# Software-pipelining the Vector engine's ranking and placing work in the source-sort tile loop, with finer counting of the `selected` semaphore

A Trainium2 kernel in raw Bass, reviewed for correctness before it was run.

## The reference

~~~python
import numpy as np
import jax
import jax.numpy as jnp
def _softmax(x, axis=-1):
    return jax.nn.softmax(x, axis=axis)
def _gelu(x):
    return jax.nn.gelu(x, approximate=True)
def _silu(x):
    return jax.nn.silu(x)
def _sigmoid(x):
    return jax.nn.sigmoid(x)
def _layernorm(x, axis=-1, eps=1e-05):
    m = jnp.mean(x, axis=axis, keepdims=True)
    v = jnp.var(x, axis=axis, keepdims=True)
    return (x - m) / jnp.sqrt(v + eps)
def _scatter_add(tgt, idx, src, axis=0):
    return tgt.at[idx].add(src)
def _segment_sum(src, seg, n):
    return jax.ops.segment_sum(src, seg, n)
kernel_name = 'mk_gnn_resnorm_d4_gnn_r8_39497f'
def setup_inputs(seed: int=0):
    np.random.seed(seed)
    _w = jnp.asarray
    def _rec_inputs():
        import jax
        import jax.numpy as jnp
        _gk = jax.random.key(seed)
        x = -0.000202 + 1 * jax.random.normal(jax.random.fold_in(_gk, 1), (12500, 64), jnp.float32)
        src = jax.random.randint(jax.random.fold_in(_gk, 2), (200000,), 0, 12500, jnp.int32)
        dst = jax.random.randint(jax.random.fold_in(_gk, 3), (200000,), 0, 12500, jnp.int32)
        _o = jnp.argsort(dst, stable=True)
        src = src[_o]
        dst = dst[_o]
        edge_attr_16 = 0.000196303 + 1.00016 * jax.random.normal(jax.random.fold_in(_gk, 12), (200000, 16), jnp.float32)
        edge_attr_32 = -5.16925e-05 + 1.00005 * jax.random.normal(jax.random.fold_in(_gk, 13), (200000, 32), jnp.float32)
        edge_weight = jax.random.uniform(jax.random.fold_in(_gk, 15), (200000,), jnp.float32, 0.0, 0.999999)
        return (x, src, dst, edge_attr_16, edge_attr_32, edge_weight)
    x, src, dst, edge_attr_16, edge_attr_32, edge_weight = _rec_inputs()
    def _L0_gnn_setup():
        import jax, jax.numpy as jnp
        import numpy as np
        N_NODES = 12500
        N_EDGES = 200000
        D_FEAT = 64
        key = jax.random.key(seed)
        k1, k2, k3 = jax.random.split(key, 3)
        x = jax.random.normal(k1, (N_NODES, D_FEAT), dtype=jnp.float32)
        edge_index = jax.random.randint(k2, (2, N_EDGES), 0, N_NODES, dtype=jnp.int64)
        edge_attr = jax.random.uniform(k3, (N_EDGES,), dtype=jnp.float32)
        return {'x': x, 'edge_index': edge_index, 'edge_attr': edge_attr}
    _L0_gnn_all = _L0_gnn_setup()
    _L0_gnn_in = {k: v for k, v in _L0_gnn_all.items() if k in ()}
    del _L0_gnn_all
    def _L1_gnn_setup():
        import jax, jax.numpy as jnp
        import numpy as np
        N_NODES = 12500
        N_EDGES = 400000
        EDGE_OUT = 32
        HID = 128
        NODE_OUT = 64
        N_GRAPHS = 16
        key = jax.random.key(seed)
        ks = jax.random.split(key, 9)
        x = jax.random.normal(ks[0], (N_NODES, 64), dtype=jnp.float32)
        edge_index = jax.random.randint(ks[1], (2, N_EDGES), 0, N_NODES, dtype=jnp.int64)
        edge_attr = jax.random.normal(ks[2], (N_EDGES, EDGE_OUT), dtype=jnp.float32)
        u = jax.random.normal(ks[3], (N_GRAPHS, 1), dtype=jnp.float32)
        batch = jnp.sort(jax.random.randint(ks[4], (N_NODES,), 0, N_GRAPHS, dtype=jnp.int64))
        d_in = 3 * EDGE_OUT + 1
        W1 = jax.random.normal(ks[5], (d_in, HID), dtype=jnp.float32) / np.sqrt(d_in)
        b1 = jnp.zeros((HID,), dtype=jnp.float32)
        W2 = jax.random.normal(ks[6], (HID, NODE_OUT), dtype=jnp.float32) / np.sqrt(HID)
        b2 = jnp.zeros((NODE_OUT,), dtype=jnp.float32)
        return {'x': x, 'edge_index': edge_index, 'edge_attr': edge_attr, 'u': u, 'batch': batch, 'W1': W1, 'b1': b1, 'W2': W2, 'b2': b2}
    _L1_gnn_all = _L1_gnn_setup()
    _L1_gnn_in = {k: v for k, v in _L1_gnn_all.items() if k in ('u', 'W1', 'b1', 'W2', 'b2')}
    del _L1_gnn_all
    def _L2_gnn_setup():
        import jax, jax.numpy as jnp
        import numpy as np
        N_NODES = 12500
        def gcn_conv(x, edge_index, W, b, num_nodes):
            src = jnp.concatenate([edge_index[0], jnp.arange(num_nodes, dtype=edge_index.dtype)])
            dst = jnp.concatenate([edge_index[1], jnp.arange(num_nodes, dtype=edge_index.dtype)])
            deg = jax.ops.segment_sum(jnp.ones_like(dst, dtype=x.dtype), dst, num_segments=num_nodes)
            dinv = jnp.where(deg > 0, jax.lax.rsqrt(deg), 0.0)
            norm = dinv[src] * dinv[dst]
            h = x @ W
            msg = h[src] * norm[:, None]
            out = jax.ops.segment_sum(msg, dst, num_segments=num_nodes)
            return out + b
        key = jax.random.key(seed)
        k1, k2, k3, k4, k5, k6 = jax.random.split(key, 6)
        d_in, d_hid, d_out = (64, 64, 64)
        x = jax.random.normal(k1, (N_NODES, d_in), dtype=jnp.float32)
        edge_index = jax.random.randint(k2, (2, 125000), 0, N_NODES, dtype=jnp.int64)
        W1 = jax.random.normal(k3, (d_in, d_hid), dtype=jnp.float32) / np.sqrt(d_in)
        b1 = jnp.zeros((d_hid,), dtype=jnp.float32)
        W2 = jax.random.normal(k4, (d_hid, d_out), dtype=jnp.float32) / np.sqrt(d_hid)
        b2 = jnp.zeros((d_out,), dtype=jnp.float32)
        return {'x': x, 'edge_index': edge_index, 'W1': W1, 'b1': b1, 'W2': W2, 'b2': b2}
    _L2_gnn_all = _L2_gnn_setup()
    _L2_gnn_in = {k: v for k, v in _L2_gnn_all.items() if k in ('W1', 'b1', 'W2', 'b2')}
    del _L2_gnn_all
    def _L3_gnn_setup():
        import jax, jax.numpy as jnp
        import numpy as np
        N, E = (12500, 200000)
        IN_DIM, OUT_DIM, EDGE_DIM, H = (64, 64, 16, 4)
        HD = OUT_DIM // H
        NEG_SLOPE = 0.2
        EPS_SOFTMAX = 1e-08
        EPS_LN = 1e-05
        key = jax.random.key(seed)
        ks = jax.random.split(key, 8)
        return {'x': jax.random.normal(ks[0], (N, IN_DIM), jnp.float32), 'edge_index': jax.random.randint(ks[1], (2, E), 0, N, jnp.int64 if jax.config.jax_enable_x64 else jnp.int32), 'edge_attr': jax.random.normal(ks[2], (E, EDGE_DIM), jnp.float32), 'W_node': jax.random.normal(ks[3], (IN_DIM, OUT_DIM), jnp.float32) / np.sqrt(IN_DIM), 'W_edge': jax.random.normal(ks[4], (EDGE_DIM, H), jnp.float32) / np.sqrt(EDGE_DIM), 'attn_src': jax.random.normal(ks[5], (H, HD), jnp.float32), 'attn_dst': jax.random.normal(ks[6], (H, HD), jnp.float32), 'ln_gamma': jnp.ones((OUT_DIM,), jnp.float32), 'ln_beta': jnp.zeros((OUT_DIM,), jnp.float32)}
    _L3_gnn_all = _L3_gnn_setup()
    _L3_gnn_in = {k: v for k, v in _L3_gnn_all.items() if k in ('W_node', 'W_edge', 'attn_src', 'attn_dst', 'ln_gamma', 'ln_beta')}
    del _L3_gnn_all
    return {'x': x, 'src': src, 'dst': dst, 'edge_attr_16': edge_attr_16, 'edge_attr_32': edge_attr_32, 'edge_weight': edge_weight, 'L1_gnn_u': _L1_gnn_in['u'], 'L1_gnn_W1': _L1_gnn_in['W1'], 'L1_gnn_b1': _L1_gnn_in['b1'], 'L1_gnn_W2': _L1_gnn_in['W2'], 'L1_gnn_b2': _L1_gnn_in['b2'], 'L2_gnn_W1': _L2_gnn_in['W1'], 'L2_gnn_b1': _L2_gnn_in['b1'], 'L2_gnn_W2': _L2_gnn_in['W2'], 'L2_gnn_b2': _L2_gnn_in['b2'], 'L3_gnn_W_node': _L3_gnn_in['W_node'], 'L3_gnn_W_edge': _L3_gnn_in['W_edge'], 'L3_gnn_attn_src': _L3_gnn_in['attn_src'], 'L3_gnn_attn_dst': _L3_gnn_in['attn_dst'], 'L3_gnn_ln_gamma': _L3_gnn_in['ln_gamma'], 'L3_gnn_ln_beta': _L3_gnn_in['ln_beta']}
def reference(x, src, dst, edge_attr_16, edge_attr_32, edge_weight, L1_gnn_u, L1_gnn_W1, L1_gnn_b1, L1_gnn_W2, L1_gnn_b2, L2_gnn_W1, L2_gnn_b1, L2_gnn_W2, L2_gnn_b2, L3_gnn_W_node, L3_gnn_W_edge, L3_gnn_attn_src, L3_gnn_attn_dst, L3_gnn_ln_gamma, L3_gnn_ln_beta):
    import jax
    import jax.numpy as jnp
    def _L0_gnn_ref(x, edge_index, edge_attr):
        import jax, jax.numpy as jnp
        import numpy as np
        N_NODES = 12500
        N_EDGES = 200000
        D_FEAT = 64
        row, col = (edge_index[0], edge_index[1])
        B = jnp.exp(-edge_attr)
        msgs = B[:, None] * x[col]
        out = jax.ops.segment_sum(msgs, row, num_segments=N_NODES)
        return out
    def _L1_gnn_ref(x, edge_index, edge_attr, u, batch, W1, b1, W2, b2):
        import jax, jax.numpy as jnp
        import numpy as np
        N_NODES = 12500
        N_EDGES = 400000
        EDGE_OUT = 32
        HID = 128
        NODE_OUT = 64
        N_GRAPHS = 16
        N = x.shape[0]
        row = edge_index[0]
        seg_sum = jax.ops.segment_sum(edge_attr, row, num_segments=N)
        seg_max = jax.ops.segment_max(edge_attr, row, num_segments=N)
        cnt = jax.ops.segment_sum(jnp.ones((edge_attr.shape[0], 1), edge_attr.dtype), row, num_segments=N)
        seg_mean = seg_sum / jnp.maximum(cnt, 1.0)
        seg_max = jnp.where(cnt > 0, seg_max, 0.0)
        h = jnp.concatenate([seg_sum, seg_max, seg_mean, u[batch]], axis=1)
        h = jax.nn.relu(h @ W1 + b1)
        return h @ W2 + b2
    def _L2_gnn_ref(x, edge_index, W1, b1, W2, b2):
        import jax, jax.numpy as jnp
        import numpy as np
        N_NODES = 12500
        def gcn_conv(x, edge_index, W, b, num_nodes):
            src = jnp.concatenate([edge_index[0], jnp.arange(num_nodes, dtype=edge_index.dtype)])
            dst = jnp.concatenate([edge_index[1], jnp.arange(num_nodes, dtype=edge_index.dtype)])
            deg = jax.ops.segment_sum(jnp.ones_like(dst, dtype=x.dtype), dst, num_segments=num_nodes)
            dinv = jnp.where(deg > 0, jax.lax.rsqrt(deg), 0.0)
            norm = dinv[src] * dinv[dst]
            h = x @ W
            msg = h[src] * norm[:, None]
            out = jax.ops.segment_sum(msg, dst, num_segments=num_nodes)
            return out + b
        n = x.shape[0]
        h = jax.nn.relu(gcn_conv(x, edge_index, W1, b1, n))
        out = jax.nn.relu(gcn_conv(h, edge_index, W2, b2, n))
        return out
    def _L3_gnn_ref(x, edge_index, edge_attr, W_node, W_edge, attn_src, attn_dst, ln_gamma, ln_beta):
        import jax, jax.numpy as jnp
        import numpy as np
        N, E = (12500, 200000)
        IN_DIM, OUT_DIM, EDGE_DIM, H = (64, 64, 16, 4)
        HD = OUT_DIM // H
        NEG_SLOPE = 0.2
        EPS_SOFTMAX = 1e-08
        EPS_LN = 1e-05
        n = x.shape[0]
        src, dst = (edge_index[0], edge_index[1])
        h = (x @ W_node).reshape(n, H, HD)
        a_src_node = jnp.einsum('nhd,hd->nh', h, attn_src)
        a_dst_node = jnp.einsum('nhd,hd->nh', h, attn_dst)
        e_score = edge_attr @ W_edge
        attn = a_src_node[src] + a_dst_node[dst] + e_score
        attn = jnp.where(attn >= 0, attn, NEG_SLOPE * attn)
        attn_max = jnp.zeros((n, H), attn.dtype).at[dst].max(attn)
        attn = jnp.exp(attn - attn_max[dst])
        attn_sum = jnp.zeros((n, H), attn.dtype).at[dst].add(attn)
        attn = attn / (attn_sum[dst] + EPS_SOFTMAX)
        msg = h[src] * attn[:, :, None]
        out = jnp.zeros((n, H, HD), h.dtype).at[dst].add(msg).reshape(n, OUT_DIM)
        y = out + h.reshape(n, OUT_DIM)
        mu = jnp.mean(y, axis=-1, keepdims=True)
        var = jnp.mean((y - mu) ** 2, axis=-1, keepdims=True)
        return (y - mu) * jax.lax.rsqrt(var + EPS_LN) * ln_gamma + ln_beta
    edge_index = jnp.stack([src, dst])
    batch0 = jnp.zeros((12500,), jnp.int32)
    x = _layernorm(x + _L0_gnn_ref(x, edge_index, edge_weight), axis=-1)
    x = _layernorm(x + _L1_gnn_ref(x, edge_index, edge_attr_32, L1_gnn_u, batch0, L1_gnn_W1, L1_gnn_b1, L1_gnn_W2, L1_gnn_b2), axis=-1)
    x = _layernorm(x + _L2_gnn_ref(x, edge_index, L2_gnn_W1, L2_gnn_b1, L2_gnn_W2, L2_gnn_b2), axis=-1)
    x = _layernorm(x + _L3_gnn_ref(x, edge_index, edge_attr_16, L3_gnn_W_node, L3_gnn_W_edge, L3_gnn_attn_src, L3_gnn_attn_dst, L3_gnn_ln_gamma, L3_gnn_ln_beta), axis=-1)
    return x
_drawn_inputs = setup_inputs
def setup_inputs(seed=0):
    import zlib
    import numpy as np
    out = dict(_drawn_inputs(seed))
    spreads = {'L1_gnn_b1': (0.0, 0.1),
     'L1_gnn_b2': (0.0, 0.1),
     'L2_gnn_b1': (0.0, 0.1),
     'L2_gnn_b2': (0.0, 0.1),
     'L3_gnn_ln_gamma': (1.0, 0.2),
     'L3_gnn_ln_beta': (0.0, 0.1)}
    factors = {}
    for name, (base, spread) in spreads.items():
        noise = np.random.default_rng([zlib.crc32(name.encode()), seed]).standard_normal(out[name].shape)
        drawn = base * np.exp(spread * noise) if base else spread * noise
        out[name] = jnp.asarray(drawn.astype(out[name].dtype))
    for name, factor in factors.items():
        out[name] = (out[name] * factor).astype(out[name].dtype)
    return out
~~~

## The kernel before

This version passed the check below.

Parts that the change does not touch are left out, as marked.

~~~python
import concourse.bass as bass
from concourse import mybir
from contextlib import ExitStack
P = 128
N_NODES, N_EDGES, D = 12500, 200000, 64
KN = -(-N_NODES // P)
NP = KN * P
J = 16
Q = 4
NB = -(-N_EDGES // (P * 2 * J))
L = NB * 2 * J
EP = P * L
E32, E16, HEADS, HID = 32, 16, 4, 128
HD = D // HEADS
LOW = 128
HIGH = NP // LOW
TW = D + E32 + 1
W01 = D + 2 * E32
W3 = D + HEADS
W3S = D + 2 * HEADS
GT = 7
NG = KN // GT
HUGE = 3.4e38
NOWHERE = float(1 << 22)
f32, bf16, i32 = mybir.dt.float32, mybir.dt.bfloat16, mybir.dt.int32
ALU, ACT, AX = mybir.AluOpType, mybir.ActivationFunctionType, mybir.AxisListType
AT = bass.IndirectOffsetOnAxis
ADDED = {
# ... lines 29 to 34 left out
PASSES, CONVS = ("src", "c1", "c2", "at"), ("c1", "c2", "at")
ORDER = dict.fromkeys(ADDED, PASSES)
# ... lines 37 to 42 left out
def upto(stage, name):
    return ORDER[name].index(stage) * ADDED[name]
def later(i):
    return not isinstance(i, int) or i > 0
def turns(eng, body, n=NB):
    body(0)
    with eng.Fori(1, n) as i:
        body(i)
class Steps:
    def __init__(self, sem, per, base=0):
        self.sem, self.per, self.base = sem, per, base
    def turn(self, i):
        self.i, self.k = i, 0
    def done(self, ins):
        ins.then_inc(self.sem, 1)
        self.k += 1
        return self.k
    def value(self, k):
        return self.i * self.per + (k + self.base)
def bc(ap, n):
    return ap.rearrange("p (a o) -> p a o", o=1).to_broadcast([ap.shape[0], ap.shape[1], n])
def bf(ap, n):
    return ap.rearrange("p (o a) -> p o a", o=1).to_broadcast([ap.shape[0], n, ap.shape[1]])
def program(nc, a, out):
    with ExitStack() as ctx:
        def sb(name, shape, dt=f32):
            return ctx.enter_context(nc.sbuf_tensor(name, shape, dt))
        def ps(name, shape):
            return ctx.enter_context(nc.psum_tensor(name, shape, f32))
        def sem(name):
            return ctx.enter_context(nc.semaphore(name))
        def dram(name, shape, dt=f32):
            return nc.dram_tensor(name, shape, dt, kind="Internal").ap()
# ... lines 76 to 192 left out
        S = {}
# ... lines 194 to 201 left out
        def rows_of(dram_ap, w):
            return dram_ap.rearrange("(p l) w -> p (l w)", p=P)
        def blk(i, h):
            return i * 2 + h
        @block.sync
        def _(sp):
# ... lines 208 to 212 left out
            sp.dma_start(dst_i[1:P, 0:1], dst_v[0:P - 1, L - 1:L], allow_slow_non_contiguous=True).then_inc(s("dst_loaded"), 16)
            sp.dma_start(decay[:, :], a["w"].rearrange("(p l) -> p l", p=P)).then_inc(s("w_loaded"), 16)
            sp.dma_start(x[:, :], a["x"].rearrange("(p k) d -> p (k d)", p=P)).then_inc(s("x_loaded"), 16)
            sp.wait_ge(s("zeros_set"), 1)
# ... lines 217 to 256 left out
            def body(i):
                for h in range(2):
                    if later(i):
                        sp.wait_ge(s(f"scattered{h}"), i * (16 * J))
                    sp.dma_start(rows[h][:, :, D:D + E32], a32_v[:, bass.ds(blk(i, h) * J, J), :])\
                      .then_inc(s(f"a32_in{h}"), 16)
                    if later(i):
                        sp.wait_ge(s("rows_ready"), i * 2 + h - 1)
                    sp.dma_start(cut[f"xs{h}"], rows_of(x_at_start, D)[:, bass.ds(blk(i, h) * (J * D), J * D)])\
                      .then_inc(s(f"xs_in{h}"), 16)
            turns(sp, body)
            for h in range(2):
                sp.wait_ge(s(f"scattered{h}"), 16 * J * NB)
            by_v = rows_of(by_src, TW)
            sp.dma_start(edge_ends[:, 1:2], by_v[:, TW - 1:TW], allow_slow_non_contiguous=True).then_inc(s("edge_ends_in"), 16)
            sp.dma_start(edge_ends[:, 2:3], by_v[:, L * TW - 1:L * TW], allow_slow_non_contiguous=True).then_inc(s("edge_ends_in"), 16)
            sp.dma_start(edge_ends[1:P, 0:1], by_v[0:P - 1, L * TW - 1:L * TW], allow_slow_non_contiguous=True).then_inc(s("edge_ends_in"), 16)
            def body(i):
                for h in range(2):
# ... lines 276 to 325 left out
        def _(pool):
# ... lines 327 to 329 left out
            pool.iota(rowno_i[:, :], pattern=[[0, 1]], base=0, channel_multiplier=1).then_inc(s("iotas"), 1)
            pool.wait_ge(s("zeroed"), 16 * (NB * 2 // 14 + 1))
            pool.wait_ge(s("x_loaded"), 16)
            pool.wait_ge(s("node_index"), 1)
            for k in range(KN):
                pool.indirect_dma_start(out=x_at_start, out_offset=AT(ap=start_i[:, k:k + 1], axis=0),
                                        in_=x[:, k * D:(k + 1) * D], in_offset=None,
                                        bounds_check=EP - 1, oob_is_err=False).then_inc(s("x_scattered"), 16)
            pool.indirect_dma_start(out=first_row[:, :], out_offset=None, in_=a["x"],
                                    in_offset=AT(ap=dst_i[:, 1:2], axis=0)).then_inc(s("first_row_in"), 16)
            def body(i):
                for h in range(2):
                    pool.wait_ge(s("rows_ready"), i * 2 + h + 1)
                    pool.wait_ge(s(f"a32_in{h}"), i * 16 + 16)
                    pool.sem_inc(s("pool_begun"), 1)
                    for k in range(J):
                        pool.indirect_dma_start(out=by_src, out_offset=AT(ap=idx_blk[h][:, k:k + 1], axis=0),
                                                in_=rows[h][:, k, :], in_offset=None)\
                            .then_inc(s(f"scattered{h}"), 16)
            turns(pool, body)
            def node_states(g, w, o):
                for h in range(2):
                    pool.wait_ge(s(f"stored{h}"), upto(g, f"stored{h}") + 16 * NB)
                pool.wait_ge(s("chunk_end"), upto(g, "chunk_end") + 1)
                for k in range(KN):
# ... lines 355 to 358 left out
            for g, w in (("c1", D), ("c2", D), ("at", W3)):
                pool.wait_ge(s("table_out"), upto(g, "table_out") + 32 if g == "at" else 16)
                if g == "at":
                    for k in range(KN):
# ... lines 363 to 369 left out
                def body(i):
                    for h in range(2):
                        pool.wait_ge(s(f"idx{h}"), upto(g, f"idx{h}") + i * 16 + 16)
                        if later(i):
                            pool.wait_ge(s("state"), upto(g, "state") + i * 2 + h - 1)
                        pool.sem_inc(s("pool_begun"), 1)
                        for k in range(J):
                            pool.indirect_dma_start(out=gb[h][:, k * w:(k + 1) * w], out_offset=None,
                                                    in_=table[g], in_offset=AT(ap=idx_blk[h][:, k:k + 1], axis=0))\
                                .then_inc(s(f"gathered{h}"), 16)
                turns(pool, body)
                node_states(g, W3S if g == "at" else D, "dst")
        def rstd(act, n):
            act.wait_ge(s("var"), upto(n, "var") + 1)
# ... lines 384 to 420 left out
        def node_args(n):
            at = KN * W3S + n * KN * HEADS
            return arena_b[:, at:at + KN * HEADS]
        @block.scalar
        def _(act):
            act.wait_ge(s("w_loaded"), 16)
            act.activation(decay[:, :], decay[:, :], ACT.Exp, scale=-1.0).then_inc(s("decay_ready"), 1)
            def turned(g, q):
                act.wait_ge(s("tile_turned"), g + 1)
# ... lines 430 to 454 left out
        def _(pe):
            for n, o in enumerate(("dst", "src")):
                if n == 0:
                    pe.wait_ge(s("consts"), 1)
                else:
                    pe.wait_ge(s("hist_read"), 1)
                pe.matmul(hist, zero_b[:, 0:HIGH], zero_b[:, 0:LOW], start=True, stop=False)
                def body(i):
                    for h in range(2):
                        pe.wait_ge(s("onehots"), upto(o, "onehots") + i * 2 + h + 1)
                        for k in range(J):
                            last = pe.matmul(hist, oh_hi[h][:, :, k], oh_lo[h][:, :, k], start=False, stop=False)
                        last.then_inc(s("onehots_used"), 1)
                turns(pe, body)
                pe.matmul(hist, zero_b[:, 0:HIGH], zero_b[:, 0:LOW], start=False, stop=True)\
                  .then_inc(s("hist_ready"), 1)
                pe.wait_ge(s("row_totals"), n + 1)
                pe.matmul(p_small[0:HIGH, 0:1], after[0:HIGH, 0:HIGH], ends_sb[:, LOW - 1:LOW], start=True,
                          stop=True).then_inc(s("row_offsets"), 1)
                if o == "dst":
                    pe.wait_ge(s("flag"), 1)
                    pe.matmul(p_small[:, 128:256], ones[:, :], diag[:, :], start=True, stop=True)\
                      .then_inc(s("flagrow"), 1)
            pe.wait_ge(s("base_ready"), 1)
            pe.matmul(hist, ident[0:HIGH, 0:HIGH], base[:, :], start=True, stop=True).then_inc(s("hist_added"), 1)
            def turn(h, k):
                q, at = k // Q % 2, slice(k % Q * P, (k % Q + 1) * P)
                turned = pe.matmul(p_hi_t[q][:, at], oh_hi[h][:, :, k], ident_b[:, :], start=True, stop=True)
                for n, w in enumerate(("hi", "lo")):
                    spread = pe.matmul(p_src[q][:, at], digit_blk[w][h][:, k:k + 1].to_broadcast([P, P]),
                                       ident_b[:, :], start=(n == 0), stop=(n == 1))
                if k % Q == Q - 1:
                    turned.then_inc(s("tile_turned"), 1)
                    spread.then_inc(s("src_spread"), 1)
            def body(i):
                for h in range(2):
                    for k in range(J):
                        t = i * (2 * J) + h * J + k
                        g = i * (2 * J // Q) + h * (J // Q) + k // Q
                        pe.wait_ge(s("snap_ready"), t + 1)
                        pe.matmul(hist, oh_hi[h][:, :, k], oh_lo[h][:, :, k], start=False, stop=True,
                                  skip_group_check=True).then_inc(s("hist_added"), 1)
                        if k % Q == 0:
                            pe.wait_ge(s("hi_t_ready"), g + 1)
                            if later(i) or h or k >= 2 * Q:
                                pe.wait_ge(s("selected"), g - 1)
                        at = slice(k % Q * P, (k % Q + 1) * P)
                        last = pe.matmul(p_cnt[k // Q % 2][:, at], hi_t[k // Q % 2][:, at], snap[k % 2],
                                         start=True, stop=True)
                        if k % Q == Q - 1:
                            last.then_inc(s("counted"), 1)
                        nh, nk = (h, k // Q * Q + Q) if k < J - Q else (1 - h, 0)
                        if k % Q == 0:
                            if nk == 0:
                                pe.wait_ge(s("tile_onehots"), i * 2 + h + 2)
                            if later(i) or h or k:
                                pe.wait_ge(s("ranked"), g)
                            turn(nh, nk)
                            turn(nh, nk + 1)
                        if k % Q == 1:
                            turn(nh, nk + 2)
                            turn(nh, nk + 3)
            pe.wait_ge(s("tile_onehots"), 1)
            for k in range(Q):
                turn(0, k)
            turns(pe, body)
            def flagrow_src():
                pe.wait_ge(s("flag"), upto("src", "flag") + 1)
                pe.matmul(p_small[:, 128:256], ones[:, :], diag[:, :], start=True, stop=True)\
                  .then_inc(s("flagrow"), 1)
            def carries(g, w):
                pe.wait_ge(s("chunk_end"), upto(g, "chunk_end") + 1)
                if g == "src":
                    flagrow_src()
                pe.matmul(p_small[0:w, 0:P], chunk_end[:, 0:w], ident[:, :], start=True, stop=True)\
                  .then_inc(s("end_t"), 1)
                if g == "at":
                    pe.matmul(p_small[0:w, 256:384], mrep, ident[:, :], start=True, stop=True)\
                      .then_inc(s("end_t"), 1)
                pe.wait_ge(s("carry_t"), upto(g, "carry_t") + 1)
                pe.matmul(p_small[:, 384:384 + w], chunk_in_t[0:w, 0:P], ident[0:w, 0:w], start=True, stop=True)\
                  .then_inc(s("carry"), 1)
                if g == "at":
                    pe.matmul(p_small[:, 0:w], chunk_max_t[0:w, 0:P], ident[0:w, 0:w], start=True, stop=True)\
                      .then_inc(s("carry"), 1)
                diag7 = diagonals(g)
                def body(i):
                    pe.wait_ge(s("diag"), upto(g, "diag") + i + 1)
                    pe.matmul(bank[1][:, :], ones[:, :], diag7[:, 0:512], start=True, stop=True)
                    pe.matmul(bank[2][:, 0:GT * P - 512], ones[:, :], diag7[:, 512:GT * P], start=True, stop=True)\
                      .then_inc(s("keys"), 1)
# ... lines 546 to 552 left out
            def dense(g, n, w):
                def body(i):
# ... lines 555 to 561 left out
                    if g == "mlp":
# ... lines 563 to 565 left out
                        pe.wait_ge(s("mlp_r"), i * 2 + 2)
                    if later(i):
                        pe.wait_ge(s("out_read"), upto(g, "out_read") + i)
                    for t in range(GT):
                        if g == "mlp":
                            last = pe.matmul(bank[5][:, t * D:(t + 1) * D], work["r"][:, t * P:(t + 1) * P], w[:, :],
                                             start=True, stop=True)
                        else:
                            last = pe.matmul(bank[5][:, t * D:(t + 1) * D], work["t"][0:n, t * P:(t + 1) * P], w[:, :],
                                             start=True, stop=True)
# ... lines 576 to 584 left out
        def _(v):
# ... lines 586 to 595 left out
            link(v.tensor_scalar(rowno_l[:, :], rowno[:, :], float(L), None, ALU.mult))
            link(v.tensor_scalar(ident[:, :], iota[:, :], rowno[:, 0:1], None, ALU.is_equal))
            link(v.tensor_copy(ident_b[:, :], ident[:, :]))
            link(v.tensor_scalar(before[:, :], iota[:, :], rowno[:, 0:1], None, ALU.is_lt))
            link(v.tensor_scalar(after[:, :], iota[:, :], rowno[:, 0:1], None, ALU.is_gt))
            link(v.memset(ones[:, :], 1.0))
            link(v.tensor_copy(iota_lo, bc(iota[:, 0:LOW], J)))
            link(v.tensor_scalar(iota_hi, bc(iota[:, 0:HIGH], J), float(LOW), None, ALU.mult))
            link(v.memset(edge_ends[:, 0:1], -1.0))
            link(v.memset(zero_b[:, :], 0.0))
# ... lines 606 to 610 left out
            for o, ids in (("dst", dst_i[:, 1:L + 1]), ("src", src_i)):
# ... lines 612 to 615 left out
                for w in ("hi", "lo"):
                    link(v.memset(digits[o, w][:, L:L + J], 0.0))
            link(v.memset(src_f[:, L:L + J], 0.0))
            link(v.tensor_copy(src_f[:, 0:L], src_i))
            link(v.tensor_tensor(same_dst[:, :], dst_i[:, 1:L + 1], dst_i[:, 0:L], ALU.is_equal))
            def of_nodes(o):
                link(v.tensor_tensor(has[o][:, :], nend[o][:, :], nstart[o][:, :], ALU.is_gt))
# ... lines 623 to 635 left out
            def of_dst():
# ... lines 637 to 642 left out
                tell("node_index")
                link(v.tensor_tensor(flag[:, :], dst_i[:, 1:2], dst_i[:, L:L + 1], ALU.is_equal))
                link(v.tensor_tensor(flag[:, :], flag[:, :], same_dst[:, 0:1], ALU.mult))
                v.wait_ge(s("bounds_out"), 32)
                link(v.tensor_scalar(diag[:, :], ident[:, :], flag[:, 0:1], None, ALU.mult))
# ... lines 648 to 650 left out
            for n, o in enumerate(("dst", "src")):
                def body(i):
                    for h in range(2):
                        if later(i):
                            v.wait_ge(s("onehots_used"), upto(o, "onehots_used") + i * 2 + h - 1)
                        elif n:
                            v.wait_ge(s("onehots_used"), NB * 2)
                        at = bass.ds(blk(i, h) * J, J)
                        v.tensor_tensor(oh_hi[h], iota_hi, bf(digits[o, "hi"][:, at], HIGH), ALU.is_equal)
                        v.tensor_tensor(oh_lo[h], iota_lo, bf(digits[o, "lo"][:, at], LOW), ALU.is_equal)\
                            .then_inc(s("onehots"), 1)
                turns(v, body)
                v.wait_ge(s("hist_ready"), n + 1)
                if n:
                    v.wait_ge(s("bounds_out"), 32)
                link(v.tensor_copy(hist_sb[:, :], hist))
                tell("hist_read")
                link(v.tensor_tensor_scan(ends_sb[:, :], ones[0:HIGH, 0:LOW], hist_sb[:, :], 0.0, ALU.mult, ALU.add))
                tell("row_totals")
                v.wait_ge(s("row_offsets"), n + 1)
                link(v.tensor_copy(offs_sb[:, :], p_small[0:HIGH, 0:1]))
                link(v.tensor_scalar(ends_sb[:, :], ends_sb[:, :], offs_sb[:, 0:1], None, ALU.add))
                starts = base if o == "src" else diag
                link(v.tensor_tensor(starts[0:HIGH, :], ends_sb[:, :], hist_sb[:, :], ALU.subtract))
                tell("bounds_ready")
                v.wait_ge(s("bounds_in"), 32 * (n + 1))
                of_nodes(o)
                if o == "dst":
                    of_dst()
            tell("base_ready")
            def digits_of(i, h, done):
                at = bass.ds(blk(i, h) * J, J)
                done(v.tensor_copy(digit_blk["hi"][h][:, :], digits["src", "hi"][:, at]))
                done(v.tensor_copy(digit_blk["lo"][h][:, :], digits["src", "lo"][:, at]))
                return done(v.tensor_copy(src_blk[:, h, :], src_f[:, at]))
            def onehots_of(i, h):
                v.tensor_tensor(oh_hi[h], iota_hi, bf(digit_blk["hi"][h][:, :], HIGH), ALU.is_equal)
                v.tensor_tensor(oh_lo[h], iota_lo, bf(digit_blk["lo"][h][:, :], LOW), ALU.is_equal)\
                    .then_inc(s("tile_onehots"), 1)
            v.wait_ge(s("onehots_used"), 2 * NB * 2)
            digits_of(0, 0, link)
            onehots_of(0, 0)
            v.wait_ge(s("decay_ready"), 1)
            v.wait_ge(s("first_row_in"), 16)
            v.wait_ge(s("tile_onehots"), 1)
            c = Steps(s("v_tiles"), 2 * (J + 6))
            def body(i):
                c.turn(i)
                for h in range(2):
                    at = bass.ds(blk(i, h) * J, J)
                    xk = c.done(v.tensor_copy(mask_blk[:, h, :], same_dst[:, at]))
                    v.wait_ge(s(f"xs_in{h}"), i * 16 + 16)
                    for k in range(J):
                        q = k % 2
                        if k:
                            old = xb[h][:, k - 1, :]
                        elif not later(i) and h == 0:
                            old = first_row[:, :]
                        else:
                            old = xb[1 - h][:, J - 1, :]
                        v.wait_ge(c.sem, c.value(xk))
                        xk = c.done(v.scalar_tensor_tensor(out=xb[h][:, k, :], in0=old, scalar=mask_blk[:, h, k:k + 1],
                                                           in1=xs[h][:, k, :], op0=ALU.mult, op1=ALU.add))
                        g = i * (2 * J // Q) + h * (J // Q) + k // Q
                        if k % Q == 0:
                            v.wait_ge(s("src_spread"), g + 1)
                        at4 = slice(k % Q * P, (k % Q + 1) * P)
                        rank = v.scalar_tensor_tensor(out=junk[q], in0=p_src[k // Q % 2][:, at4],
                                                      scalar=src_blk[:, h, k:k + 1], in1=before[:, :],
                                                      op0=ALU.is_equal, op1=ALU.mult,
                                                      accum_out=rank_blk[:, h, k:k + 1])
                        if k % Q == 0:
                            v.wait_ge(s("counted"), g + 1)
                        place = v.scalar_tensor_tensor(out=junk[2 + q], in0=p_cnt[k // Q % 2][:, at4], scalar=1.0,
                                                       in1=oh_lo[h][:, :, k], op0=ALU.mult, op1=ALU.mult,
                                                       accum_out=sel_blk[:, h, k:k + 1])
                        if k % Q == Q - 1:
                            rank.then_inc(s("ranked"), 1)
                            place.then_inc(s("selected"), 1)
                        if k == J // 2:
                            ni, nh = (i, 1) if h == 0 else (i + 1, 0)
                            if later(i) or h:
                                v.wait_ge(s("hist_added"), (i * 2 + h) * J + 1)
                            dk = digits_of(ni, nh, c.done)
                        if k == J // 2 + 1:
                            v.wait_ge(c.sem, c.value(dk))
                            onehots_of(ni, nh)
                    v.wait_ge(s("selected"), (i * 2 + h + 1) * (J // Q))
                    v.wait_ge(c.sem, c.value(xk))
                    if later(i):
                        v.wait_ge(s(f"scattered{h}"), i * (16 * J))
                    c.done(v.tensor_tensor(rows[h][:, :, 0:D], xb[h], bc(decay[:, at], D), ALU.mult))
                    c.done(v.tensor_copy(rows[h][:, :, TW - 1:TW], bc(src_f[:, at], 1)))
                    v.tensor_tensor(idx_blk[h][:, :], rank_blk[:, h, :], sel_blk[:, h, :], ALU.add)\
                        .then_inc(s("rows_ready"), 1)
                assert c.k == c.per, (c.k, c.per)
            turns(v, body)
            v.wait_ge(s("rows_ready"), NB * 2)
            v.wait_ge(s("edge_ends_in"), 48)
            link(v.memset(chunk_end[:, 0:D + E32], 0.0))
            link(v.memset(chunk_end[:, D + E32:W01], -HUGE))
            link(v.tensor_copy(prev_src[:, :], edge_ends[:, 0:1]))
            c2 = Steps(s("v_src"), 2 * (5 + 2 * J - 1))
            WS = D + E32
            def body(i):
                c2.turn(i)
                for h in range(2):
                    v.wait_ge(s(f"tb_in{h}"), i * 16 + 16)
                    if later(i):
                        v.wait_ge(s(f"stored{h}"), upto("src", f"stored{h}") + i * 16)
                    if later(i) or h:
                        v.wait_ge(s("state"), upto("src", "state") + i * 2 + h)
                    ids = tb[h][:, :, TW - 1]
                    c2.done(v.tensor_tensor(mask_blk[:, h, 0:1], tb[h][:, 0, TW - 1:TW], prev_src[:, :], ALU.is_equal))
                    m = c2.done(v.tensor_tensor(mask_blk[:, h, 1:J], ids[:, 1:J], ids[:, 0:J - 1], ALU.is_equal))
                    v.wait_ge(c2.sem, c2.value(m))
                    c2.done(v.tensor_copy(prev_src[:, :], tb[h][:, J - 1, TW - 1:TW]))
                    m = c2.done(v.tensor_scalar(cap_blk[:, h, :], mask_blk[:, h, :], 2.0, -1.0, ALU.mult, ALU.add))
                    v.wait_ge(c2.sem, c2.value(m))
                    xk = mk = c2.done(v.tensor_scalar(cap_blk[:, h, :], cap_blk[:, h, :], HUGE, None, ALU.mult))
                    for k in range(J):
                        new = st[h][:, k * W01:(k + 1) * W01]
                        if k:
                            old = st[h][:, (k - 1) * W01:k * W01]
                        elif not later(i) and h == 0:
                            old = chunk_end[:, :]
                        else:
                            old = st[1 - h][:, (J - 1) * W01:J * W01]
                        v.wait_ge(c2.sem, c2.value(xk))
                        xk = c2.done(v.scalar_tensor_tensor(out=new[:, 0:WS], in0=old[:, 0:WS],
                                                            scalar=mask_blk[:, h, k:k + 1],
                                                            in1=tb[h][:, k, 0:WS], op0=ALU.mult, op1=ALU.add))
                        v.wait_ge(c2.sem, c2.value(mk))
                        ins = v.scalar_tensor_tensor(out=new[:, WS:W01], in0=old[:, WS:W01],
                                                     scalar=cap_blk[:, h, k:k + 1],
                                                     in1=tb[h][:, k, D:WS], op0=ALU.min, op1=ALU.max)
                        if k < J - 1:
                            mk = c2.done(ins)
                        else:
                            ins.then_inc(s("state"), 1)
                assert c2.k == c2.per, (c2.k, c2.per)
            turns(v, body)
            def chunk_ends(g, w):
                v.wait_ge(s("state"), upto(g, "state") + NB * 2)
                link(v.tensor_copy(chunk_end[:, 0:w], st[1][:, (J - 1) * w:J * w]))
            chunk_ends("src", W01)
            link(v.tensor_tensor(flag[:, :], edge_ends[:, 1:2], edge_ends[:, 2:3], ALU.is_equal))
            link(v.tensor_tensor(edge_ends[:, 0:1], edge_ends[:, 0:1], edge_ends[:, 1:2], ALU.is_equal))
            link(v.tensor_tensor(flag[:, :], flag[:, :], edge_ends[:, 0:1], ALU.mult))
            link(v.tensor_scalar(diag[:, :], ident[:, :], flag[:, 0:1], None, ALU.mult))
# ... lines 801 to 816 left out
            def lookups(g, o, w):
                diag7 = diagonals(g)
                grp = diag7.rearrange("p (t n) -> p t n", n=P)
                def body(i):
                    if later(i):
                        v.wait_ge(s("carried"), upto(g, "carried") + i)
                    v.tensor_tensor(grp, bf(ident[:, :], GT), bc(key[o][:, bass.ds(i * GT, GT)], P), ALU.mult)\
                        .then_inc(s("diag"), 1)
                    v.wait_ge(s("keys"), upto(g, "keys") + i + 1)
                    v.tensor_scalar(diag7[:, 0:512], bank[1][:, :], rowno_l[:, 0:1], None, ALU.is_equal)
                    v.tensor_scalar(diag7[:, 512:GT * P], bank[2][:, 0:GT * P - 512], rowno_l[:, 0:1], None,
                                    ALU.is_equal).then_inc(s("pick"), 1)
                    v.wait_ge(s("carried"), upto(g, "carried") + i + 1)
                    for b, t0, n in ((bank[3], 0, 4), (bank[4], 4, GT - 4)):
                        ins = v.tensor_copy(
                            arena_b[:, bass.ds(i * (GT * w) + t0 * w, n * w)].rearrange("p (t c) -> p t c", c=w),
                            b[:, 0:n * P].rearrange("p (t c) -> p t c", c=P)[:, :, 0:w])
                    ins.then_inc(s("lk"), 1)
# ... lines 835 to 838 left out
            def views(w):
                return (arena_a[:, 0:KN * w].rearrange("p (k c) -> p k c", c=w),
                        arena_b[:, 0:KN * w].rearrange("p (k c) -> p k c", c=w))
            def nodes(ap):
                return ap.rearrange("p (k c) -> p k c", k=KN)
            got, car = views(W01)
            hs = has["src"]
            link(v.tensor_tensor(got[:, :, 0:WS], got[:, :, 0:WS], bc(hs[:, :], WS), ALU.mult))
            link(v.tensor_tensor(got[:, :, 0:WS], got[:, :, 0:WS], car[:, :, 0:WS], ALU.add))
            link(v.tensor_scalar(tmpk[:, :], key["src"][:, :], 0.0, None, ALU.is_ge))
            link(v.tensor_scalar(tmpk[:, :], tmpk[:, :], HUGE, -HUGE, ALU.mult, ALU.add))
            link(v.tensor_tensor(car[:, :, WS:W01], car[:, :, WS:W01], bc(tmpk[:, :], E32), ALU.add))
            link(v.tensor_tensor(got[:, :, WS:W01], got[:, :, WS:W01], car[:, :, WS:W01], ALU.max))
            link(v.tensor_tensor(got[:, :, WS:W01], got[:, :, WS:W01], bc(hs[:, :], E32), ALU.mult))
            def layer_norm(n, y, z, scratch):
                y3, z3, s3 = nodes(y), nodes(z), nodes(scratch)
                link(v.tensor_reduce(stat1[:, :], y3, AX.X, ALU.add))
                link(v.tensor_scalar(stat1[:, :], stat1[:, :], 1.0 / D, None, ALU.mult))
                link(v.tensor_tensor(z3, y3, bc(stat1[:, :], D), ALU.subtract))
                link(v.tensor_tensor(s3, z3, z3, ALU.mult))
                link(v.tensor_reduce(stat2[:, :], s3, AX.X, ALU.add))
# ... lines 860 to 862 left out
                link(v.reciprocal(stat2[:, :], stat2[:, :]))
                link(v.tensor_tensor(z3, z3, bc(stat2[:, :], D), ALU.mult))
            ND = KN * D
            xf = x[:, :]
# ... lines 867 to 876 left out
            def body(i):
                if later(i):
                    v.wait_ge(s("mlp_out"), i)
                part = arena_a[:, bass.ds(i * (GT * W01), GT * W01)].rearrange("p (t c) -> p t c", c=W01)
                v.tensor_copy(hin[:, :, 0:2 * E32], part[:, :, D:W01])
                v.tensor_tensor(hin[:, :, 2 * E32:], part[:, :, D:D + E32], bc(tmpk[:, bass.ds(i * GT, GT)], E32),
                                ALU.mult).then_inc(s("grp"), 1)
                v.wait_ge(s("prod"), upto("mlp", "prod") + i + 1)
                y = work["y"][:, bass.ds(i * (GT * D), GT * D)]
                v.tensor_tensor(y, bank[5][:, 0:GT * D], x[:, bass.ds(i * (GT * D), GT * D)], ALU.add)\
                    .then_inc(s("out_read"), 1)
                v.wait_ge(s("out_read"), upto("mlp", "out_read") + i + 1)
# ... lines 889 to 895 left out
            def dense(g, source, w):
                def body(i):
                    v.tensor_copy(work["g"][:, 0:GT * D], source[:, bass.ds(i * (GT * D), GT * D)])\
                        .then_inc(s("grp"), 1)
                    v.wait_ge(s("prod"), upto(g, "prod") + i + 1)
                    to = hrows[:, bass.ds(i * (GT * w), GT * w)].rearrange("p (t c) -> p t c", c=w)[:, :, 0:D]
                    prod = bank[5][:, 0:GT * D].rearrange("p (t c) -> p t c", c=D)
                    if g == "at":
                        ins = v.tensor_copy(to, prod)
                    else:
                        ins = v.tensor_tensor(to, prod, bc(dinv[:, bass.ds(i * GT, GT)], D), ALU.mult)
                    ins.then_inc(s("out_read"), 1)
                turns(v, body, NG)
                v.wait_ge(s("out_read"), upto(g, "out_read") + NG)
            def conv(g, source):
# ... lines 911 to 914 left out
                def body(i):
                    cc.turn(i)
                    for h in range(2):
# ... lines 918 to 923 left out
                        for k in range(J):
# ... lines 925 to 928 left out
                            else:
                                old = st[1 - h][:, (J - 1) * D:J * D]
                            v.wait_ge(cc.sem, cc.value(xk))
                            ins = v.scalar_tensor_tensor(out=st[h][:, k * D:(k + 1) * D], in0=old,
                                                         scalar=mask_blk[:, h, k:k + 1],
# ... lines 934 to 993 left out
            def body(i):
                ca.turn(i)
                def then(ins):
                    k = ca.done(ins)
                    v.wait_ge(ca.sem, ca.value(k))
                for h in range(2):
                    if later(i):
# ... lines 1001 to 1016 left out
                    for hd in range(HEADS):
                        k = ca.done(v.tensor_tensor_scan(mx[:, hd, 1:J + 1], m, lk[:, hd, :], mx[:, hd, 0:1],
                                                         ALU.mult, ALU.max))
                    v.wait_ge(ca.sem, ca.value(k))
                    then(v.tensor_tensor(ex, mx[:, :, 0:J], bf(m, HEADS), ALU.mult))
                    then(v.tensor_tensor(ex, ex, mx[:, :, 1:J + 1], ALU.subtract))
# ... lines 1023 to 1103 left out
_NAMES = {
# ... lines 1105 to 1110 left out
def kernel(**inputs):
# ... lines 1112 to 1116 left out
    for short, name in _NAMES.items():
# ... lines 1118 to 1125 left out
        aps[short] = nc.dram_tensor(f"in_{short}", v.shape, mybir.dt.from_np(v.dtype), kind="ExternalInput").ap()
    out = nc.dram_tensor("out_x", (NP, D), f32, kind="ExternalOutput").ap()
# ... lines 1128 to 1131 left out
~~~

## The change

The Vector engine's tile loop is split into `stage_a`, which runs the state recurrence and the rank of one quad, and `stage_b`, which places the quad before it, so that counts from TensorE have a whole quad of Vector work to hide behind. Each block's last quad, with its `rows` and `idx_blk` outputs, is finished during the first quad of the next block, and one call after the loop drains the last block. `selected` now counts tiles instead of quads, which orders the scratch writes of the places, and TensorE's wait is scaled to match. The next block's digits and one-hots are made after quad 1.

~~~diff
--- before.py
+++ after.py
@@ -496,9 +496,9 @@
                                   skip_group_check=True).then_inc(s("hist_added"), 1)
                         if k % Q == 0:
                             pe.wait_ge(s("hi_t_ready"), g + 1)
                             if later(i) or h or k >= 2 * Q:
-                                pe.wait_ge(s("selected"), g - 1)
+                                pe.wait_ge(s("selected"), (g - 1) * Q)
                         at = slice(k % Q * P, (k % Q + 1) * P)
                         last = pe.matmul(p_cnt[k // Q % 2][:, at], hi_t[k // Q % 2][:, at], snap[k % 2],
                                          start=True, stop=True)
                         if k % Q == Q - 1:
@@ -692,60 +692,67 @@
             onehots_of(0, 0)
             v.wait_ge(s("decay_ready"), 1)
             v.wait_ge(s("first_row_in"), 16)
             v.wait_ge(s("tile_onehots"), 1)
-            c = Steps(s("v_tiles"), 2 * (J + 6))
+            c = Steps(s("v_tiles"), 2 * (J + 4))
+            def stage_a(i, h, quad, xk):
+                for k in range(quad * Q, quad * Q + Q):
+                    if k:
+                        old = xb[h][:, k - 1, :]
+                    elif not later(i) and h == 0:
+                        old = first_row[:, :]
+                    else:
+                        old = xb[1 - h][:, J - 1, :]
+                    v.wait_ge(c.sem, c.value(xk))
+                    xk = c.done(v.scalar_tensor_tensor(out=xb[h][:, k, :], in0=old, scalar=mask_blk[:, h, k:k + 1],
+                                                       in1=xs[h][:, k, :], op0=ALU.mult, op1=ALU.add))
+                    if k % Q == 0:
+                        v.wait_ge(s("src_spread"), i * (2 * J // Q) + h * (J // Q) + quad + 1)
+                    rank = v.scalar_tensor_tensor(out=junk[k % 2], in0=p_src[quad % 2][:, k % Q * P:(k % Q + 1) * P],
+                                                  scalar=src_blk[:, h, k:k + 1], in1=before[:, :],
+                                                  op0=ALU.is_equal, op1=ALU.mult, accum_out=rank_blk[:, h, k:k + 1])
+                rank.then_inc(s("ranked"), 1)
+                return xk
+            def stage_b(i, h, quad):
+                group = i * (2 * J // Q) + h * (J // Q) + quad
+                v.wait_ge(s("counted"), group + 1)
+                for k in range(quad * Q, quad * Q + Q):
+                    place = v.scalar_tensor_tensor(out=junk[2 + k % 2], in0=p_cnt[quad % 2][:, k % Q * P:(k % Q + 1) * P],
+                                                   scalar=1.0, in1=oh_lo[h][:, :, k], op0=ALU.mult, op1=ALU.mult,
+                                                   accum_out=sel_blk[:, h, k:k + 1])
+                    place.then_inc(s("selected"), 1)
+                    if k % 2:
+                        v.wait_ge(s("selected"), group * Q + k % Q + 1)
+                if quad == J // Q - 1:
+                    at = bass.ds(blk(i, h) * J, J)
+                    if later(i):
+                        v.wait_ge(s(f"scattered{h}"), i * (16 * J))
+                    v.tensor_tensor(rows[h][:, :, 0:D], xb[h], bc(decay[:, at], D), ALU.mult)
+                    v.tensor_copy(rows[h][:, :, TW - 1:TW], bc(src_blk[:, h, :], 1))
+                    v.tensor_tensor(idx_blk[h][:, :], rank_blk[:, h, :], sel_blk[:, h, :], ALU.add)\
+                        .then_inc(s("rows_ready"), 1)
             def body(i):
                 c.turn(i)
                 for h in range(2):
-                    at = bass.ds(blk(i, h) * J, J)
-                    xk = c.done(v.tensor_copy(mask_blk[:, h, :], same_dst[:, at]))
+                    xk = c.done(v.tensor_copy(mask_blk[:, h, :], same_dst[:, bass.ds(blk(i, h) * J, J)]))
                     v.wait_ge(s(f"xs_in{h}"), i * 16 + 16)
-                    for k in range(J):
-                        q = k % 2
-                        if k:
-                            old = xb[h][:, k - 1, :]
-                        elif not later(i) and h == 0:
-                            old = first_row[:, :]
-                        else:
-                            old = xb[1 - h][:, J - 1, :]
-                        v.wait_ge(c.sem, c.value(xk))
-                        xk = c.done(v.scalar_tensor_tensor(out=xb[h][:, k, :], in0=old, scalar=mask_blk[:, h, k:k + 1],
-                                                           in1=xs[h][:, k, :], op0=ALU.mult, op1=ALU.add))
-                        g = i * (2 * J // Q) + h * (J // Q) + k // Q
-                        if k % Q == 0:
-                            v.wait_ge(s("src_spread"), g + 1)
-                        at4 = slice(k % Q * P, (k % Q + 1) * P)
-                        rank = v.scalar_tensor_tensor(out=junk[q], in0=p_src[k // Q % 2][:, at4],
-                                                      scalar=src_blk[:, h, k:k + 1], in1=before[:, :],
-                                                      op0=ALU.is_equal, op1=ALU.mult,
-                                                      accum_out=rank_blk[:, h, k:k + 1])
-                        if k % Q == 0:
-                            v.wait_ge(s("counted"), g + 1)
-                        place = v.scalar_tensor_tensor(out=junk[2 + q], in0=p_cnt[k // Q % 2][:, at4], scalar=1.0,
-                                                       in1=oh_lo[h][:, :, k], op0=ALU.mult, op1=ALU.mult,
-                                                       accum_out=sel_blk[:, h, k:k + 1])
-                        if k % Q == Q - 1:
-                            rank.then_inc(s("ranked"), 1)
-                            place.then_inc(s("selected"), 1)
-                        if k == J // 2:
+                    for quad in range(J // Q):
+                        xk = stage_a(i, h, quad, xk)
+                        if quad:
+                            stage_b(i, h, quad - 1)
+                        elif h:
+                            stage_b(i, 0, J // Q - 1)
+                        elif later(i):
+                            stage_b(i - 1, 1, J // Q - 1)
+                        if quad == 1:
                             ni, nh = (i, 1) if h == 0 else (i + 1, 0)
                             if later(i) or h:
                                 v.wait_ge(s("hist_added"), (i * 2 + h) * J + 1)
-                            dk = digits_of(ni, nh, c.done)
-                        if k == J // 2 + 1:
-                            v.wait_ge(c.sem, c.value(dk))
+                            v.wait_ge(c.sem, c.value(digits_of(ni, nh, c.done)))
                             onehots_of(ni, nh)
-                    v.wait_ge(s("selected"), (i * 2 + h + 1) * (J // Q))
-                    v.wait_ge(c.sem, c.value(xk))
-                    if later(i):
-                        v.wait_ge(s(f"scattered{h}"), i * (16 * J))
-                    c.done(v.tensor_tensor(rows[h][:, :, 0:D], xb[h], bc(decay[:, at], D), ALU.mult))
-                    c.done(v.tensor_copy(rows[h][:, :, TW - 1:TW], bc(src_f[:, at], 1)))
-                    v.tensor_tensor(idx_blk[h][:, :], rank_blk[:, h, :], sel_blk[:, h, :], ALU.add)\
-                        .then_inc(s("rows_ready"), 1)
                 assert c.k == c.per, (c.k, c.per)
             turns(v, body)
+            stage_b(NB - 1, 1, J // Q - 1)
             v.wait_ge(s("rows_ready"), NB * 2)
             v.wait_ge(s("edge_ends_in"), 48)
             link(v.memset(chunk_end[:, 0:D + E32], 0.0))
             link(v.memset(chunk_end[:, D + E32:W01], -HUGE))
~~~

## The check

The check is the build for the chip, then a run in the instruction-level simulator with its race detector on. The run must end, and the outputs must be finite and agree with the reference within bounds. The ways it can end:

A. it passes
B. a data race: two accesses to the same memory (SBUF, PSUM or DRAM) that nothing orders, a PSUM bank conflict among them
C. a semaphore race: a wait that different increments can meet, or an increment or clear that is not ordered with a wait and can change what the wait sees
D. deadlock or hang: instructions wait on each other for ever, whether the build finds the cycle, the simulator stops, or the run times out
E. NaN or inf turns up in an output or on the way
F. wrong values: finite, but they differ from the reference by more than the check allows
G. a read of memory that was never written or still holds another tile's data, or an access out of bounds
H. the build refuses the kernel: no space, an operand or instruction that the hardware rules do not allow, or a check of the builder such as low-precision accumulation
I. the chip stops the program with an error

## The review, before the run

Write A(g) and B(g) for the two stages of quad g (eight quads per trip). Vector runs A(0), A(1) B(0), A(2) B(1), and so on, with B(4b+3) inside quad 0 of block b+1.

**`selected`.** Every place increments it, so B(0) to B(n) give 4(n+1). TensorE refills `p_cnt[g%2]` after `pe.wait_ge(s("selected"), (g - 1) * Q)`, which means B(g-2) is complete, the last reader of that bank. At g=2 this is 4; at i=1, g=8 it is 28, which is B(6). Vector's own wait is `group * Q + k % Q + 1`, and `group * Q` is exactly the count before the group. The old wait in quad units is removed; no other use is visible.

**`p_src`.** `ranked` still rises once per quad, on the last rank. Refilling quad g+1 waits `ranked >= g`, which is A(g-1), the same parity. This is safe.

**Deadlock.** TensorE's quad g needs B(g-2), A(g-1) and, in a block's last quad, `tile_onehots >= i*2+h+2`.
- A(g) needs the turn made in TensorE's quad g-1, which needs A(g-2), B(g-3) and, where quad g-1 is a block's last, those `tile_onehots`. B(g-1) needs `counted >= g`. All of these come earlier in Vector's order.
- The one-hots of block b+1 are made after B(4b), before TensorE's quad 4b+3 needs them.
- `rows_ready` for block b-2 now comes in quad 0 of block b-1. Sync's load of `xs` for block b waits for count b-1, and Vector needs that load only at the start of block b. No cycle.

**Step counter.** Each half does 1 mask copy, 16 recurrence steps and 3 digit copies, so 20; two halves make 40 = `2 * (J + 4)`. The assertion holds. `stage_b` does not touch `c`, so calling it for another block is harmless.

**Deferred tail, the least trusted place.** `stage_b(i - 1, 1, J // Q - 1)` runs in block (i,0).
- It reads `src_blk[:, 1, :]` and `oh_lo[1]`. `digits_of(i, 1)` and `onehots_of(i, 1)` overwrite these only after quad 1. The other parity works the same way.
- It reads `xb[1]`, including row 15. `stage_a` of the new block first waits on the new mask copy, which was issued after that row. In the final drain, the `selected` waits on later Vector instructions cover it. The old code already relied on Vector finishing in order: `rank_blk` was covered by the last place.
- `scattered1 >= (i-1)*256` is the right count for block i-1; it is 0 at i=1, where the buffer is fresh. The drain uses 48*256. `idx_blk` is written behind the same wait.
- At i=0, h=0 neither branch runs. The drain at `NB - 1` supplies the last `rows_ready`, 98 in all.

**Scratch reuse.** `rank` alternates `junk[0]` and `junk[1]`; the wait on the preceding `xb` step covers the rank two tiles earlier, also across quads and blocks. `place` alternates `junk[2]` and `junk[3]` with a wait after every pair.

**Earlier one-hots.** `hist_added >= (i*2+h)*J+1` includes the initial base matmul and all tiles of the previous block. TensorE's reads of that half's one-hots and digits, turns included, precede those matmuls. Vector's last place on `oh_lo[nh]` was in quad 0.

**Values.** `src_blk` is a copy of `src_f` over the same slice. It must hold ids up to 12500 exactly, since the rank compares it for equality, so the id column of `rows` is unchanged. The drain reads half 1, while padding digits go to half 0. Arithmetic order is unchanged.

**Build.** `i - 1` feeds a dynamic slice of `decay`, with offsets from 16. `i + 1` in slices and `g - 1` in waits were already accepted. There are a few more register waits per trip. No new storage is used.

What remains is hidden code: a ScalarE or Sync wait on `selected` in quad units, or a quirk of the expression `i - 1`. Neither is suggested by what is shown.

A 0.88, B 0.04, C 0.01, D 0.02, E 0.005, F 0.02, G 0.005, H 0.015, I 0.005

Forecast: A

## The result

The version passed the check.

## Which parts matter

Each of these was run through the same check:

- the change without its part at lines 700 to 730 (from `at = bass.ds(blk(i, h) * J, J)`) of the kernel before: deadlocked ("DeadlockException: Deadlock detected! / simulate(): machine quiescent with 64 timeline(s) still parked — deadlock: /   core 0 I-3095: parked on SemWait { wait: SyncWait { sync_type: semaphore, id: 147, ant_name: Some("hist_added"), wait_mode: sem_ge_imm, wait_value: Some(11), wait_reg: None }, receive_overhead_ns: 8 }")

## Why

The count of `selected` is the first risk. Before, one increment ended each quad. Now `place.then_inc(s("selected"), 1)` runs per tile, and TensorE's threshold becomes `(g - 1) * Q`. At g = 2 that is 4, so B(0), the last reader of `p_cnt[0]`, is complete before TensorE refills that buffer. At g = 8 it is 28, so B(6) is complete.

The run with lines 700 to 730 of the old body kept shows the slip. That mixture raises `selected` once per quad but keeps the scaled threshold.
- TensorE, at tile 8 (g = 2), first issues the tile's histogram matmul. It then stands at `pe.wait_ge(s("selected"), (g - 1) * Q)` for 4, ahead of the matmuls that raise `counted` to 3.
- Vector, at its tile 8, stands at `v.wait_ge(s("counted"), g + 1)` for 3, ahead of the places that would raise `selected` again. It has raised it to 2.

So each waits for the other. The base matmul and tiles 0 to 8 make `hist_added` 10, so a wait for 11 can never be met. The message shows exactly such a wait. It is not Vector's printed one, whose values are 17, 33 and so on. The mixture also loses every `rows_ready` increment inside the loop, which would have stopped it later in any case.

PSUM stays ordered with the stages shifted. TensorE turns quad g+1 into `p_src[(g+1) % 2]` only after `pe.wait_ge(s("ranked"), g)`, so A(g-1) has read that buffer. The new order A(g), B(g-1) does not close a cycle. B(g-1) needs `counted >= g`, which TensorE raises after A(g-2) and B(g-3), both earlier in Vector's order.

The deferred last quad keeps its inputs. `stage_b(i - 1, 1, J // Q - 1)` runs in quad 0 of the next block, while `digits_of` and `onehots_of` rewrite that half only under `if quad == 1:`. Making them under quad 0, ahead of the `stage_b` call, would have changed `oh_lo` and `src_blk` under the unfinished block (not run).

Row 15 of `xb` is complete before the deferred multiply: `stage_a` waits on the new mask copy, issued after that row. In the drain, waits on later places cover it. `xb[1]` is rewritten only in block (i, 1), whose first step waits on a mask copy issued after the deferred multiply.

Outputs are reused safely. `v.wait_ge(s(f"scattered{h}"), i * (16 * J))` takes the deferred block's own number. At i = 1 the call gives 0, right for the first use of half 1. The drain gives 48 * 256. The drain `stage_b(NB - 1, 1, J // Q - 1)` supplies the last of 98 `rows_ready` increments. Without it, `v.wait_ge(s("rows_ready"), NB * 2)` would wait for ever (not run).

The step counter matches: 1 + 16 + 3 per half, 40 per trip, which is `2 * (J + 4)`. Values keep their arithmetic order, and `src_blk` copies the same slice of `src_f`.

The pass settles the whole version for this check, race detector included. The partial run tests the mismatched units; it stopped at tile 8, before the missing tail could matter. No run removes one `scattered`, `ranked` or step wait alone, so how far each is needed rests on reading. No timing is shown.

## On a chip

Several orderings rest on a later Vector instruction's semaphore also covering an earlier one, such as the rank's `accum_out` before the add into `idx_blk`. The Trainium skill's page "VectorE: DVE Perf Modes" says that back-to-back Vector instructions with no semaphore can read stale data, and that one Vector instruction in between removed this in the cases measured. No chip run is shown that tests whether these later increments suffice. The speed gained by the overlap is likewise not shown.

## The review in hindsight

The forecast was right. The deciding step was to treat the finer increment and the scaled wait as one change and put numbers to it: "At g=2 this is 4; at i=1, g=8 it is 28, which is B(6)". The partial run later failed exactly where those units were pulled apart.

Tracing the deferred tail against `if quad == 1:` and counting the drain's `rows_ready` closed the other serious doubt.

One gap is real. For `xb[1]` the review checked that row 15 is written before the deferred read, but not that the read precedes the next overwrite. It is safe, because block (i, 1) opens with `v.wait_ge(c.sem, c.value(xk))` on a mask copy issued after the multiply. That line deserved the same sentence as the others.

## What to carry to other kernels

When a semaphore's unit changes, for example from once per group to once per item, recount every wait on it; the run with the old increments and the new threshold deadlocked. When work is pushed into the next trip, check for each of its inputs both the producing write and the next overwrite, and count the drain after the loop. To place a deadlock, count which value the parked wait can still reach: here 10 against 11 pointed to the tile.
